# A change to a kernel

A Trainium2 kernel in raw Bass. Each change is traced through the code before it is run; then its result is given, and at the end why.

## The inputs

The reference program's inputs, by name, type and shape:

~~~text
x: float32 [16, 256, 512]
ctx_1024: float32 [16, 256, 256]
fside_BxSx2_0: float32 [16, 256, 2]
g_xattn: float32 [1]
g_ffn: float32 [1]
L0_xattn_Wq: float32 [512, 512]
L0_xattn_Wkv: float32 [256, 1024]
L0_xattn_Wout: float32 [512, 512]
L0_xattn_bout: float32 [512]
L0_ffn_gate_w: float32 [512, 8]
L0_ffn_up_w: float32 [512, 2048]
L0_ffn_down_w: float32 [2048, 512]
L0_ffn_expert_weight: float32 [512, 512]
L0_ffn_ln_gamma: float32 [512]
L0_ffn_ln_beta: float32 [512]
~~~

## The kernel

This version passes the check below. Parts that the changes do not touch are left out, as marked.

~~~python
from contextlib import ExitStack
import numpy as np
import concourse.bass as bass
from concourse import mybir
from concourse.alu_op_type import AluOpType as ALU
F32 = mybir.dt.float32
F32R = mybir.dt.float32r
ACT = mybir.ActivationFunctionType
AX = mybir.AxisListType
P = 128
B, S, D = 16, 256, 512
CD = 256
NH, HD = 32, 16
INTER, NEXP = 2048, 8
EPS = 1e-5
ROPE_BASE = 10000.0
POS = 2
HALF = HD // POS // 2
ANG = POS * HALF
TT = S // P
KC = D // P
CC = CD // P
NT = B * TT
STEPS = NH // 2
GROUPS = NH // 4
SCALE = 1.0 / float(np.sqrt(HD))
MC = INTER // P
BLK = 512
NB = B * S // BLK
UT = BLK // P
INC = 16
Q_PARTS = (0, 1, 0)
K_PARTS = (0, 0, 1)
ROWS_A = 3 * HD
ROWS_B = ROWS_A + 2
STACK_DMAS = 2 * len(Q_PARTS) * 2
PASSES = ((0, 0), (1, 0), (0, 1))
PREP_JOBS = ("K0", "X0", "Q0", "kT0", "qT0", "X1", "Q1", "K1", "qT1", "kT1")
PREP_SPLITS = tuple(job for job in PREP_JOBS if job[0] == "X" or job[1] == "T")
ROPES = tuple(job for job in PREP_JOBS if job[0] in "QK")
MID_JOBS = ("m0", "V0", "V1", "m1")
V_DONE = MID_JOBS.index("V1") + 1
POOL_ORDER = (0, "K0", "Q0", 1, "Q1", "K1")
TAIL_JOBS = ("a00", "a10", "a01", "a11", "aT0", "O0", "aT1", "O1")
LN_AT = (0, 5)
LATE = (0, 0, 0, 0, 0, 0, 0, 0, 0, 0, 0, 0, 0, 0, 0, 0)
SLOTS = {
    (0, 1): ["p:K0"], (1, 0): ["t:a01"], (1, 1): ["p:X0"], (2, 0): ["t:a11"], (2, 1): ["p:Q0<"],
    (3, 0): ["n:m1"], (3, 1): ["p:Q0"], (4, 0): ["t:aT0"], (4, 1): ["p:kT0"], (5, 0): ["p:qT0"],
    (5, 1): ["t:O0<"], (6, 0): ["p:X1"], (6, 1): ["t:O0"], (7, 1): ["p:Q1<"], (8, 0): ["t:aT1"],
    (8, 1): ["p:Q1"], (9, 0): ["m:m0"], (9, 1): ["p:K1"], (10, 0): ["p:qT1"], (10, 1): ["t:O1<"],
    (11, 0): ["p:kT1"], (11, 1): ["t:O1"], (12, 1): ["m:V0"], (13, 0): ["h:a00"], (13, 1): ["m:V1"],
    (14, 0): ["h:a10"],
}
def jobs_of(kinds):
    return [(x[0], x[2:]) for at in sorted(SLOTS) for x in SLOTS[at] if x[0] in kinds and x[-1] != "<"]
assert [x for _, x in jobs_of("p")] == list(PREP_JOBS)
assert jobs_of("th") == [("t", x) for x in TAIL_JOBS[2:]] + [("h", x) for x in TAIL_JOBS[:2]]
assert jobs_of("mn") == [("n", MID_JOBS[-1])] + [("m", x) for x in MID_JOBS[:-1]]
CUT = [x[2:-1] for items in SLOTS.values() for x in items if x[-1] == "<"]
def some(count):
    return not isinstance(count, int) or count > 0
def within(b):
    return not isinstance(b, int) or 0 <= b < B
def flamingo_gated(nc, x, ctxT, posT, g_x, g_f, wq, wkv, wout, bout, gate, up, down, wexp, gamma, beta, out):
    xt_d = x.rearrange("b (t p) d -> (b t) p d", p=P)
    out_d = out.rearrange("b (t p) d -> (b t) p d", p=P)
    ctx_d = ctxT.rearrange("b (c p) s -> b p c s", p=P)
    qk_d = [[[nc.dram_tensor(f"{x}T_{'hl'[part]}_{par}", [D, S], F32, kind="Internal").ap() for part in range(2)]
             for x in "qk"] for par in range(2)]
    x1_d = nc.dram_tensor("x1_scratch", [NT, P, D], F32, kind="Internal").ap()
    with ExitStack() as stack:
        def sem(name):
            return stack.enter_context(nc.semaphore(name))
        def bank(name, shape):
            return stack.enter_context(nc.psum_tensor(name, shape, F32))
        pA = bank("pA", [P, 2, 512])
        pB = bank("pB", [P, 2, 512])
        pO = bank("pO", [P, 512])
        pP = bank("pP", [P, 512])
        pM = bank("pM", [P, 512])
        pT = bank("pT", [P, 512])
        acc = [pA[:, 0, :], pA[:, 1, :], pB[:, 0, :], pB[:, 1, :]]
        pU = [pO[:, :], pP[:, :]]
        pE = pM[:, :]
        pX = pT[:, :]
        def keep(name, shape, dt=F32):
            return stack.enter_context(nc.sbuf_tensor(name, shape, dt))
        ident = keep("ident", [P, P])
        g_att = keep("g_att", [P, 1])
        g_ffn = keep("g_ffn", [P, 1])
        neg_half = keep("neg_half", [P, 1])
        stats = keep("stats", [P, 6])
        meanvar = keep("meanvar", [P, 2])
        var_eps = keep("var_eps", [P, 1])
        rstd = keep("rstd", [P, 1])
        first = ExitStack()
        def sb1(name, shape, dt=F32):
            return first.enter_context(nc.sbuf_tensor(name, shape, dt))
        wq_s = [sb1(f"wq{i}", [P, KC, D], F32R) for i in range(2)]
        wk_s = [sb1(f"wk{i}", [P, CC, D], F32R) for i in range(2)]
        wv_s = [sb1(f"wv{i}", [P, CC, D], F32R) for i in range(2)]
        wo_s = [sb1(f"wo{i}", [P, KC, D], F32R) for i in range(2)]
        st_q = [sb1(f"stq{i}", [P, STEPS, S], F32R) for i in range(2)]
        st_k = [sb1(f"stk{i}", [P, STEPS, S], F32R) for i in range(2)]
        qT = [sb1(f"qT{i}", [P, KC, S], F32R) for i in range(2)]
        kT = [sb1(f"kT{i}", [P, KC, S], F32R) for i in range(2)]
        probs = sb1("probs", [P, 4, 2, TT, S])
        v_s = [sb1(f"v{i}", [P, TT, NH, HD + 1]) for i in range(2)]
        ctx_raw = sb1("ctx_raw", [P, CC, S])
        ctx_s = [[sb1(f"ctx{i}{j}", [P, CC, S], F32R) for j in range(2)] for i in range(2)]
        xin = [sb1(f"xin{i}", [P, D]) for i in range(2)]
        xn = sb1("xn", [P, D])
        xnT = [sb1(f"xnT{i}", [P, KC, P], F32R) for i in range(2)]
        rot = {"Q": sb1("rot_q", [P, D]), "K": sb1("rot_k", [P, D])}
# ... lines 116 to 134 left out
        def sb2(name, shape, dt=F32):
            return second.enter_context(nc.sbuf_tensor(name, shape, dt))
        up_s = [sb2(f"up{i}", [P, KC, INTER], F32R) for i in range(2)]
        dn_s = [sb2(f"dn{i}", [P, MC, D], F32R) for i in range(2)]
        ex_s = [sb2(f"ex{i}", [P, KC, D], F32R) for i in range(2)]
        gt_s = [sb2(f"gt{i}", [P, KC, NEXP], F32R) for i in range(2)]
        gt_raw = sb2("gt_raw", [P, KC, NEXP])
        fT = [[sb2(f"fT{i}{j}", [P, KC, BLK], F32R) for j in range(2)] for i in range(2)]
        relu = [sb2(f"relu{i}", [P, BLK]) for i in range(2)]
        hid = [[sb2(f"hid{i}{j}", [P, BLK], F32R) for j in range(2)] for i in range(2)]
        fx = sb2("fx", [P, D])
        fres = sb2("fres", [P, D])
        y_s = sb2("y_s", [P, UT, D])
        g_gamma = sb2("g_gamma", [P, D])
        g_beta = sb2("g_beta", [P, D])
        gl = sb2("gl", [NEXP, BLK])
        glT = sb2("glT", [P, UT, NEXP])
        top = sb2("top", [P, UT, 8])
        route = [sb2(f"route{i}", [P, UT]) for i in range(2)]
        second.close()
        ident_made = sem("ident_made")
        consts_made = sem("consts_made")
        k_ones = sem("k_ones")
        o_zeroed = sem("o_zeroed")
        passed = sem("passed")
        small_in = sem("small_in")
        w_raw = [sem(f"w_raw{k}") for k in range(4)]
        w_hi = sem("w_hi")
        w_lo = sem("w_lo")
        gates_made = sem("gates_made")
        bias_made = sem("bias_made")
        setup = sem("setup")
        trig = sem("trig")
        tables = sem("tables")
        x_in = [sem(f"x_in{t}") for t in range(2)]
        ctx_in = sem("ctx_in")
        ctx_split = sem("ctx_split")
        st_made = sem("st_made")
        mv_made = sem("mv_made")
        ve_made = sem("ve_made")
        rstd_made = sem("rstd_made")
        xn_made = sem("xn_made")
        p_done = sem("p_done")
        p_taken = sem("p_taken")
        p_hi = sem("p_hi")
        roped = sem("roped")
        turned_out = sem("turned_out")
        st_in = [sem(f"st_in{h}") for h in range(2)]
        a_done = sem("a_done")
        max_done = sem("max_done")
        m_done = sem("m_done")
        m_taken = sem("m_taken")
        m_hi = sem("m_hi")
        m_in = sem("m_in")
        b_done = sem("b_done")
        exp_done = sem("exp_done")
        av_done = sem("av_done")
        av_taken = sem("av_taken")
        t_done = sem("t_done")
        t_taken = sem("t_taken")
        t_hi = sem("t_hi")
        rd_made = sem("rd_made")
        res_in = [sem(f"res_in{t}") for t in range(2)]
        res_made = sem("res_made")
        x1_made = sem("x1_made")
        x1_out = [sem(f"x1_out{t}") for t in range(2)]
        f_small = sem("f_small")
        gb_made = sem("gb_made")
        gt_hi = sem("gt_hi")
        gt_lo = sem("gt_lo")
        fx_in = sem("fx_in")
        fxn_made = sem("fxn_made")
        x_done = sem("x_done")
        x_taken = sem("x_taken")
        x_hi = sem("x_hi")
        top_made = sem("top_made")
        route_made = sem("route_made")
        u_done = sem("u_done")
        relu_made = sem("relu_made")
        hid_hi = sem("hid_hi")
        sq_made = sem("sq_made")
        hid_lo = sem("hid_lo")
        d_done = sem("d_done")
        e_done = sem("e_done")
        e_taken = sem("e_taken")
        y_made = sem("y_made")
        z_made = sem("z_made")
        fres_in = sem("fres_in")
        fin = sem("fin")
        out_made = sem("out_made")
        out_out = [sem(f"out_out{u}") for u in range(UT)]
        chunks = []
# ... lines 227 to 232 left out
        for c in range(KC):
            chunks.append((wout[c * P:(c + 1) * P, :], wo_s, c))
        W1 = len(chunks)
        up_d = up.rearrange("(c p) n -> p c n", p=P)
        ffn_chunks = []
        for m in range(MC):
            ffn_chunks += [("up", m), ("dn", m)]
            if m >= 7 and m < 7 + KC:
                ffn_chunks.append(("ex", m - 7))
        chunk_no = {key: W1 + k for k, key in enumerate(ffn_chunks)}
        w_early = ffn_chunks[:5]
        def w_at(m):
            return ffn_chunks[5 + 3 * m:5 + 3 * (m + 1)]
        def ffn_chunk(key):
            kind, m = key
            if kind == "up":
                return up_d[:, :, m * P:(m + 1) * P], [w[:, :, m * P:(m + 1) * P] for w in up_s]
            if kind == "dn":
                return down[m * P:(m + 1) * P, :], [w[:, m, :] for w in dn_s]
            return wexp[m * P:(m + 1) * P, :], [w[:, m, :] for w in ex_s]
        def raw2(k, key):
            r = y_s[:, k % 4, :]
            return r.rearrange("p (c n) -> p c n", c=KC) if key[0] == "up" else r
        def alone(eng):
            eng.sem_inc(passed, 1)
        block = stack.enter_context(nc.Block())
        def phase1(eng, iteration, ahead=0):
            for i in range(-2, 2):
                iteration(i, i)
            with eng.Fori(0, (B - 4) // 2 - ahead) as trip:
                iteration(2 * trip + 2, 0)
                iteration(2 * trip + 3, 1)
            for i in range(B - 2 - 2 * ahead, B + 1):
                iteration(i, i)
        @block.sync
        def _(sp):
            sp.dma_start(g_att[:], g_x.partition_broadcast(P)).then_inc(small_in, INC)
            sp.dma_start(g_ffn[:], g_f.partition_broadcast(P)).then_inc(small_in, INC)
            sp.dma_start(gbout[:], bout.partition_broadcast(P)).then_inc(small_in, INC)
            sp.dma_start(pos_s, posT).then_inc(small_in, INC)
            for k, (src, _, _) in enumerate(chunks):
                if k >= 4:
                    sp.wait_ge(w_lo, k - 3)
                sp.dma_start(raw1[k % 4], src).then_inc(w_raw[k % 4], INC)
            def load_x(b):
                for t in range(TT):
                    n = b * TT + t
                    if some(n - 1):
                        sp.wait_ge(xn_made, n - 1)
                    alone(sp)
                    sp.dma_start(xin[t][:], xt_d[n]).then_inc(x_in[t], INC)
                if some(b):
                    sp.wait_ge(ctx_split, 2 * b)
                alone(sp)
                sp.dma_start(ctx_raw[:], ctx_d[b]).then_inc(ctx_in, INC)
            def store_turned(b, par):
                sp.wait_ge(p_taken, len(PREP_JOBS) * (b + 1))
                alone(sp)
                if some(b - 1):
                    for half in range(2):
                        sp.wait_ge(st_in[half], INC * STACK_DMAS * (b - 1))
                        alone(sp)
                for dst, src in zip(qk_d[par], (qT, kT)):
                    for part in range(2):
                        sp.dma_start(dst[part].rearrange("(c p) s -> p c s", p=P),
                                     src[part][:].bitcast(F32)).then_inc(turned_out, INC)
            def load_stacks(b, par, half):
                sp.wait_ge(turned_out, 4 * INC * (b + 1))
                alone(sp)
                if some((b - 2) * STEPS + 8 * (half + 1)):
                    sp.wait_ge(b_done, (b - 2) * STEPS + 8 * (half + 1))
                for dst, src, parts in ((st_q[par], qk_d[par][0], Q_PARTS), (st_k[par], qk_d[par][1], K_PARTS)):
                    for r, part in enumerate(parts):
                        heads = src[part].rearrange("(l q d) s -> q d l s", q=2, d=HD)
                        for q in range(2):
                            row = 64 * q + HD * r
                            sp.dma_start(dst[row:row + HD, 8 * half:8 * half + 8, :].bitcast(F32),
                                         heads[q, :, 8 * half:8 * half + 8, :]).then_inc(st_in[half], INC)
            def load_max(b, par, half):
                sp.wait_ge(m_taken, len(MID_JOBS) * b + MID_JOBS.index(f"m{half}") + 1)
                for part in range(2):
                    for q in range(2):
                        row = 64 * q + ROWS_A + part
                        sp.dma_start(st_q[par][row:row + 1, 8 * half:8 * half + 8, :].bitcast(F32),
                                     mT[part][q:NH // 2:2, :].bitcast(F32)).then_inc(m_in, INC)
            def iteration(i, par):
                b2, b1, bt = i + 2, i + 1, i - 1
                def store_x1(t):
                    n = bt * TT + t
                    sp.wait_ge(x1_made, n + 1)
                    alone(sp)
                    sp.dma_start(x1_d[n], xres[t][:]).then_inc(x1_out[t], INC)
                if within(b1):
                    load_stacks(b1, (par + 1) % 2, 1)
                if within(i):
                    load_max(i, par % 2, 1)
                if within(bt):
                    for t in range(TT):
                        n = bt * TT + t
                        if some(bt):
                            sp.wait_ge(x1_out[t], INC * bt)
                        alone(sp)
                        sp.dma_start(xres[t][:], xt_d[n]).then_inc(res_in[t], INC)
                    store_x1(0)
                if within(b1):
                    load_max(b1, (par + 1) % 2, 0)
                if within(i + 3):
                    load_x(i + 3)
                if within(b2):
                    store_turned(b2, par % 2)
                    load_stacks(b2, par % 2, 0)
                if within(bt):
                    store_x1(1)
            load_x(0)
            sp.wait_ge(k_ones, 1)
            phase1(sp, iteration, ahead=1)
            for t in range(TT):
                sp.wait_ge(x1_out[t], INC * B)
            sp.dma_start(g_gamma[:], gamma.partition_broadcast(P)).then_inc(f_small, INC)
            sp.dma_start(g_beta[:], beta.partition_broadcast(P)).then_inc(f_small, INC)
            sp.dma_start(gt_raw[:], gate.rearrange("(c p) e -> p c e", p=P)).then_inc(f_small, INC)
            def load_fx(n):
                if some(n):
                    sp.wait_ge(x_done, x_job(n - 1) + 1)
                alone(sp)
                sp.dma_start(fx[:], x1_d[n]).then_inc(fx_in, INC)
            def x_job(n):
                return (UT + 2) * (n // UT) + n % UT
            def load_w(key):
                k = chunk_no[key]
                sp.wait_ge(w_lo, k - 3)
                sp.dma_start(raw2(k, key), ffn_chunk(key)[0]).then_inc(w_raw[k % 4], INC)
# ... lines 365 to 368 left out
            def next_fx(j, u):
                sp.wait_ge(x_done, (UT + 2) * (j + 1) + u if u else (UT + 2) * j + UT)
                alone(sp)
                sp.dma_start(fx[:], x1_d[(j + 1) * UT + u]).then_inc(fx_in, INC)
            def fblock(j, first_block=False, last=False):
                if not first_block:
                    for u in range(UT):
                        n = (j - 1) * UT + u
                        sp.dma_start(fres[:], x1_d[n]).then_inc(fres_in, INC)
                        sp.wait_ge(out_made, n + 1)
                        alone(sp)
                        sp.dma_start(out_d[n], y_s[:, u, :]).then_inc(out_out[u], INC)
                if first_block:
                    for m in range(MC):
                        if m + 2 in X_AT:
                            next_fx(j, X_AT.index(m + 2))
                        for key in w_at(m):
                            load_w(key)
# ... lines 387 to 398 left out
        def _(pool):
            nc.gpsimd.memset(ident[:], 0.0).then_inc(ident_made, 1)
            nc.gpsimd.memset(neg_half[:], -0.5)
            for i in range(2):
                last = nc.gpsimd.memset(v_s[i][:, :, :, HD:HD + 1], 1.0)
            last.then_inc(consts_made, 1)
            pool.wait_ge(ident_made, 1)
            nc.gpsimd.affine_select(out=ident[:], in_=ident[:], compare_op=ALU.not_equal, fill=1.0, base=0,
                                    pattern=[[-1, P]], channel_multiplier=1).then_inc(ident_made, 1)
            def inv_std(count):
                pool.wait_ge(mv_made, count)
                if some(count - 1):
                    pool.wait_ge(rstd_made, count - 1)
                alone(pool)
                nc.gpsimd.tensor_scalar_add(var_eps[:], meanvar[:, 1:2], EPS).then_inc(ve_made, 1)
                pool.wait_ge(ve_made, count)
                nc.gpsimd.tensor_tensor(rstd[:], var_eps[:], neg_half[:], ALU.pow).then_inc(rstd_made, 1)
            def rope_sum(b, name):
                r = ROPES.index(name)
                pool.wait_ge(p_taken, len(PREP_JOBS) * b + PREP_JOBS.index(name) + 1)
                t1 = rot[name[0]]
                nc.gpsimd.tensor_tensor(t1[:], t1[:], rot2[:], ALU.add).then_inc(roped, 1)
            def split_ctx(b, par):
                pool.wait_ge(ctx_in, INC * (b + 1))
                hi, lo = ctx_s[par]
                if some(b - 1):
                    pool.wait_ge(m_done, len(MID_JOBS) * (b - 2) + V_DONE)
                alone(pool)
                nc.gpsimd.tensor_copy(hi[:], ctx_raw[:]).then_inc(ctx_split, 1)
                pool.wait_ge(ctx_split, 2 * b + 1)
                nc.gpsimd.tensor_tensor(lo[:], ctx_raw[:], hi[:].bitcast(F32), ALU.subtract).then_inc(ctx_split, 1)
# ... lines 430 to 447 left out
            def ffn_inv_std(count):
                inv_std(NT + count)
            def finish_y(j, u, count):
                n = j * UT + u
                ffn_inv_std(count)
                y = y_s[:, u, :]
                pool.wait_ge(z_made, n + 1)
                nc.gpsimd.tensor_tensor(y, y, g_gamma[:], ALU.mult).then_inc(fin, 1)
                pool.wait_ge(fres_in, INC * (n + 1))
                nc.gpsimd.tensor_tensor(fres[:], fres[:], g_beta[:], ALU.add).then_inc(fin, 1)
                pool.wait_ge(fin, 2 * n + 2)
                nc.gpsimd.tensor_tensor(y, y, fres[:], ALU.add).then_inc(out_made, 1)
            for u in range(UT):
                ffn_inv_std(u + 1)
            pool.wait_ge(gb_made, 2)
            def fblock(j, first_block=False, last=False):
                done = 2 * UT * j
                if not first_block:
                    for u in range(UT):
                        finish_y(j - 1, u, done + u + 1)
                if not last:
                    for u in range(UT):
                        ffn_inv_std(done + UT + u + 1)
            fblock(0, first_block=True)
            with pool.Fori(0, (NB - 2) // 2) as trip:
                fblock(2 * trip + 1)
                fblock(2 * trip + 2)
            fblock(NB - 1, last=True)
            for u in range(UT):
                finish_y(NB - 1, u, 2 * UT * NB - UT + u + 1)
        @block.scalar
        def _(act):
            act.wait_ge(setup, 8)
            nc.scalar.activation(sin_a, ang.rearrange("p n a j -> p n (a j)"), ACT.Sin).then_inc(trig, 1)
            nc.scalar.activation(cos_a, turns.rearrange("p n a j -> p n (a j)"), ACT.Sin).then_inc(trig, 1)
            act.wait_ge(small_in, INC * 4)
            nc.scalar.activation(g_att[:], g_att[:], ACT.Tanh).then_inc(gates_made, 1)
            nc.scalar.activation(g_ffn[:], g_ffn[:], ACT.Tanh).then_inc(gates_made, 1)
            for k, (_, dst, c) in enumerate(chunks):
                act.wait_ge(w_raw[k % 4], INC * (k // 4 + 1))
                nc.scalar.copy(dst[0][:, c, :], raw1[k % 4]).then_inc(w_hi, 1)
            def job(kind, name, i, par):
                if kind == "p":
                    b, par = i + 2, par % 2
                    if not within(b) or name not in PREP_SPLITS:
                        return
                    act.wait_ge(p_done, len(PREP_JOBS) * b + PREP_JOBS.index(name) + 1)
                    psum = pP[:, :].rearrange("p (c s) -> p c s", c=KC)
                    t = int(name[-1])
                    if name[0] == "X":
                        nc.scalar.copy(xnT[0][:], psum).then_inc(p_hi, 1)
                        return
                    if some(b):
                        act.wait_ge(turned_out, 4 * INC * b)
                    if name[0] == "q":
                        nc.scalar.mul(qT[0][:, :, t * P:(t + 1) * P], psum, SCALE).then_inc(p_hi, 1)
                    else:
                        nc.scalar.copy(kT[0][:, :, t * P:(t + 1) * P], psum).then_inc(p_hi, 1)
                elif kind in "mn":
                    b = i + 1 if kind == "m" else i
                    par = (par + 1) % 2 if kind == "m" else par % 2
                    if not within(b):
                        return
                    act.wait_ge(m_done, len(MID_JOBS) * b + MID_JOBS.index(name) + 1)
                    k = int(name[-1])
                    if name[0] == "V":
                        if some(b - 1):
                            act.wait_ge(av_done, GROUPS * (b - 1))
                        nc.scalar.copy(v_s[par][:, k, :, 0:HD],
                                       pM[:, :].rearrange("p (h e) -> p h e", h=NH)).then_inc(m_taken, 1)
                    else:
                        if some(2 * b + k):
                            act.wait_ge(m_in, 4 * INC * (2 * b + k))
                        nc.scalar.copy(mT[0][:], pM[0:NH // 2, 0:S]).then_inc(m_hi, 1)
                else:
                    b = i - 1 if kind == "t" else i
                    if not within(b) or name[:2] != "aT":
                        return
                    act.wait_ge(t_done, len(TAIL_JOBS) * b + TAIL_JOBS.index(name) + 1)
                    nc.scalar.copy(aT[0][:], pT[:, :].rearrange("p (c s) -> p c s", c=KC)).then_inc(t_hi, 1)
            def take_av(b, g):
                act.wait_ge(av_done, GROUPS * b + g + 1)
                need = len(TAIL_JOBS) * (b - 1) + (2 if g < GROUPS // 2 else 4)
                if some(need):
                    act.wait_ge(t_done, need)
                nc.scalar.copy(av_s[:, g, :], pO[:, 0:S]).then_inc(av_taken, 1)
            def iteration(i, par):
                for s in range(STEPS):
                    for item in SLOTS.get((s, 0), []):
                        if item[-1] != "<":
                            job(item[0], item[2:], i, par)
                    if within(i):
                        if s >= 2 and s % 2 == 0:
                            take_av(i, s // 2 - 1)
                        act.wait_ge(b_done, STEPS * i + s + 1)
                        if some(GROUPS * i + s // 2 - 1):
                            act.wait_ge(av_done, GROUPS * i + s // 2 - 1)
                        nc.scalar.activation(probs[:, s % 4, :, :, :].rearrange("p a b s -> p a (b s)"),
                                             pB[:, :, :], ACT.Exp).then_inc(exp_done, 1)
# ... lines 547 to 549 left out
                if within(i):
                    take_av(i, GROUPS - 1)
            phase1(act, iteration)
            for t in range(TT):
                act.wait_ge(x1_out[t], INC * B)
            act.wait_ge(f_small, 3 * INC)
            nc.scalar.copy(gt_s[0][:], gt_raw[:]).then_inc(gt_hi, 1)
            def split(key):
                k = chunk_no[key]
                act.wait_ge(w_raw[k % 4], INC * (k // 4 + 1))
                nc.scalar.copy(ffn_chunk(key)[1][0], raw2(k, key)).then_inc(w_hi, 1)
            def turned(j, par, u):
                act.wait_ge(x_done, (UT + 2) * j + u + 1)
                nc.scalar.copy(fT[par][0][:, :, u * P:(u + 1) * P],
                               pX.rearrange("p (c s) -> p c s", c=KC)).then_inc(x_hi, 1)
            def fblock(j, par, first_block=False, last=False):
                for m in range(MC):
                    a = MC * j + m
                    act.wait_ge(u_done, a + 1)
                    if some(a - 1):
                        act.wait_ge(hid_lo, a - 1)
                    nc.scalar.activation(relu[m % 2][:], pU[m % 2], ACT.Relu).then_inc(relu_made, 1)
                    act.wait_ge(relu_made, a + 1)
                    if some(a - 1):
                        act.wait_ge(d_done, a - 1)
                    nc.scalar.activation(hid[m % 2][0][:], relu[m % 2][:], ACT.Square).then_inc(hid_hi, 1)
                    if m == 1:
                        act.wait_ge(x_done, (UT + 2) * j + UT + 1)
                        nc.scalar.copy(gl[:], pX[0:NEXP, :]).then_inc(x_taken, 1)
                    if not last and m in X_AT:
                        turned(j + 1, (par + 1) % 2, X_AT.index(m))
                    if m in E_AT:
                        u = E_AT.index(m)
                        expert_out(j, par, u)
                    if first_block:
                        for key in w_at(m):
                            split(key)
            def expert_out(j, par, u):
                act.wait_ge(e_done, UT * j + u + 1)
                act.wait_ge(route_made, j + 1)
                if isinstance(j, int) and j == 0:
                    act.wait_ge(w_lo, W1 + len(ffn_chunks))
                else:
                    act.wait_ge(out_out[u], INC * j)
                nc.scalar.activation(y_s[:, u, :], pE, ACT.Copy,
                                     scale=route[par % 2][:, u:u + 1]).then_inc(e_taken, 1)
# ... lines 596 to 599 left out
            fblock(0, 0, first_block=True)
            with act.Fori(0, (NB - 2) // 2) as trip:
                fblock(2 * trip + 1, 1)
                fblock(2 * trip + 2, 0)
            fblock(NB - 1, 1, last=True)
        @block.tensor
        def _(pe):
# ... lines 607 to 609 left out
            pe.wait_ge(w_lo, W1)
            def product(dst, lhs, rhs, chunks_, half=None):
                low = chunks_ // 2 if half == 1 else 0
                high = chunks_ // 2 if half == 0 else chunks_
                for c in range(low, high):
                    for a, w in PASSES:
                        last = nc.tensor.matmul(dst, lhs(a, c), rhs(w, c), start=(c == 0 and (a, w) == PASSES[0]),
                                                stop=(c == chunks_ - 1 and (a, w) == PASSES[-1]))
                return last
            def turn(dst, src):
                for c in range(KC):
                    last = nc.tensor.transpose(dst[:, c * P:(c + 1) * P], src(c), ident[:])
                return last
            def job(kind, name, i, par):
                name, half = (name[:-1], 0) if name[-1] == "<" else (name, 1 if name in CUT else None)
                if kind == "p":
                    b, par = i + 2, par % 2
                    if not within(b):
                        return
                    pos = PREP_JOBS.index(name)
                    if half != 1 and some(len(PREP_JOBS) * b + pos):
                        pe.wait_ge(p_taken, len(PREP_JOBS) * b + pos)
                    t = int(name[-1])
                    if name[0] == "X":
                        pe.wait_ge(xn_made, TT * b + t + 1)
                        last = turn(pP, lambda c: xn[:, c * P:(c + 1) * P])
                    elif name[0] == "Q":
                        last = product(pP[:, :], lambda a, c: xnT[a][:, c, :], lambda w, c: wq_s[w][:, c, :], KC,
                                       half)
                    elif name[0] == "K":
                        pe.wait_ge(ctx_split, 2 * b + 2)
                        last = product(pP[:, :], lambda a, c: ctx_s[par][a][:, c, t * P:(t + 1) * P],
                                       lambda w, c: wk_s[w][:, c, :], CC)
                    else:
                        src = rot[name[0].upper()]
                        pe.wait_ge(roped, len(ROPES) * b + ROPES.index(name[0].upper() + name[-1]) + 1)
                        last = turn(pP, lambda c: src[:, c * P:(c + 1) * P])
                    if half != 0:
                        last.then_inc(p_done, 1)
                elif kind in "mn":
                    b = i + 1 if kind == "m" else i
                    par = (par + 1) % 2 if kind == "m" else par % 2
                    if not within(b):
                        return
                    pos = MID_JOBS.index(name)
                    k = int(name[-1])
                    if some(len(MID_JOBS) * b + pos):
                        pe.wait_ge(m_taken, len(MID_JOBS) * b + pos)
                    if name[0] == "V":
                        last = product(pM[:, :], lambda a, c: ctx_s[par][a][:, c, k * P:(k + 1) * P],
# ... lines 660 to 666 left out
                else:
                    b = i - 1 if kind == "t" else i
                    if not within(b):
                        return
                    pos = TAIL_JOBS.index(name)
                    if half != 1 and some(len(TAIL_JOBS) * b + pos):
                        pe.wait_ge(t_taken, len(TAIL_JOBS) * b + pos)
                    if name[:2] == "aT":
                        last = turn(pT, lambda c: attn[int(name[-1])][:, c * P:(c + 1) * P])
                    elif name[0] == "O":
                        last = product(pT[:, :], lambda a, c: aT[a][:, c, :], lambda w, c: wo_s[w][:, c, :], KC,
                                       half)
                    else:
                        t, heads = int(name[1]), int(name[2])
                        pe.wait_ge(av_taken, GROUPS * b + GROUPS // 2 * (heads + 1))
                        last = turn(pT, lambda c: av_s[:, GROUPS // 2 * heads + c, t * P:(t + 1) * P])
                    if half != 0:
                        last.then_inc(t_done, 1)
            def logits_a(b, par, s):
                if s % 8 == 0:
                    pe.wait_ge(st_in[s // 8], INC * STACK_DMAS * (b + 1))
                if some(STEPS * b + s):
                    pe.wait_ge(max_done, STEPS * b + s)
                for t in range(TT):
                    for q in range(2):
                        rows = slice(64 * q, 64 * q + ROWS_A)
                        last = nc.tensor.matmul(pA[:, q, t * S:(t + 1) * S], st_q[par][rows, s, t * P:(t + 1) * P],
                                                st_k[par][rows, s, :], start=True, stop=True)
                last.then_inc(a_done, 1)
            def logits_b(b, par, s):
                if s % 8 == 0:
                    pe.wait_ge(m_in, 4 * INC * (2 * b + s // 8 + 1))
                if some(STEPS * b + s):
                    pe.wait_ge(exp_done, STEPS * b + s)
                for t in range(TT):
                    for q in range(2):
                        rows = slice(64 * q, 64 * q + ROWS_B)
                        last = nc.tensor.matmul(pB[:, q, t * S:(t + 1) * S], st_k[par][rows, s, t * P:(t + 1) * P],
                                                st_q[par][rows, s, :], start=True, stop=True)
                last.then_inc(b_done, 1)
            def times_v(b, par, g):
                pe.wait_ge(exp_done, STEPS * b + 2 * g + 2)
                if g == 0:
                    pe.wait_ge(m_taken, len(MID_JOBS) * b + V_DONE)
                if some(GROUPS * b + g):
                    pe.wait_ge(av_taken, GROUPS * b + g)
                for t in range(TT):
                    for j in range(4):
                        last = nc.tensor.matmul(pO[32 * j:32 * j + HD + 1, 0:S], v_s[par][:, t, 4 * g + j, :],
                                                probs[:, (2 * g + j // 2) % 4, j % 2, t, :],
                                                start=(t == 0), stop=(t == TT - 1))
                last.then_inc(av_done, 1)
# ... lines 719 to 733 left out
            def turned(j, u):
                n = UT * j + u
                pe.wait_ge(fxn_made, n + 1)
                if some((UT + 2) * j + u):
                    pe.wait_ge(x_taken, (UT + 2) * j + u)
                turn(pX, lambda c: fx[:, c * P:(c + 1) * P]).then_inc(x_done, 1)
            def routing(j, par):
                pe.wait_ge(x_taken, (UT + 2) * j + UT)
                product(pX[0:NEXP, :], lambda a, c: gt_s[a][:, c, :], lambda w, c: fT[par][w][:, c, :],
                        KC).then_inc(x_done, 1)
            def routing_turned(j):
                pe.wait_ge(x_taken, (UT + 2) * j + UT + 1)
                alone(pe)
                for u in range(UT):
                    last = nc.tensor.transpose(pX[:, u * NEXP:(u + 1) * NEXP], gl[:, u * P:(u + 1) * P],
                                               ident[0:NEXP, 0:NEXP])
                last.then_inc(x_done, 1)
            def hidden(j, par, m, first_block):
                a = MC * j + m
                if some(a - 1):
                    pe.wait_ge(relu_made, a - 1)
                if m == 0:
                    pe.wait_ge(x_taken, (UT + 2) * j + UT)
                if first_block:
                    pe.wait_ge(w_lo, chunk_no["up", m] + 1)
                product(pU[m % 2], lambda x_, c: up_s[x_][:, c, m * P:(m + 1) * P],
                        lambda w, c: fT[par][w][:, c, :], KC).then_inc(u_done, 1)
            def shared(j, m, first_block):
                a = MC * j + m
                pe.wait_ge(hid_lo, a + 1)
                if m == 0 and some(UT * j):
                    pe.wait_ge(y_made, UT * j)
                if first_block:
                    pe.wait_ge(w_lo, chunk_no["dn", m] + 1)
                for u in range(UT):
                    for k, (x_, w) in enumerate(PASSES):
                        last = nc.tensor.matmul(acc[u], hid[m % 2][x_][:, u * P:(u + 1) * P], dn_s[w][:, m, :],
                                                start=(m == 0 and k == 0), stop=(m == MC - 1 and k == 2))
                last.then_inc(d_done, 1)
            def expert(j, par, u, first_block):
                if first_block:
                    pe.wait_ge(w_lo, chunk_no["ex", KC - 1] + 1)
                if some(UT * j + u):
                    pe.wait_ge(e_taken, UT * j + u)
                product(pE, lambda a, c: fT[par][a][:, c, u * P:(u + 1) * P], lambda w, c: ex_s[w][:, c, :],
                        KC).then_inc(e_done, 1)
            def fblock(j, par, first_block=False, last=False):
                for m in range(MC):
# ... lines 782 to 788 left out
                    if not last and m in X_AT:
                        turned(j + 1, X_AT.index(m))
                    if m in E_AT:
                        expert(j, par, E_AT.index(m), first_block)
                shared(j, MC - 1, first_block)
            for u in range(UT):
# ... lines 795 to 802 left out
        def _(dve):
            nc.vector.memset(pO[:, :], 0.0).then_inc(o_zeroed, 1)
            for i in range(2):
                for r in (32, 96):
                    last = nc.vector.memset(st_k[i][r:r + 32, :, :].bitcast(F32), 1.0)
            last.then_inc(k_ones, 1)
            dve.wait_ge(small_in, INC * 4)
# ... lines 810 to 819 left out
            nc.vector.tensor_scalar(turns, turns, -round_to, None, ALU.add).then_inc(setup, 1)
            for k, part in enumerate((hi_pi, two_pi - hi_pi)):
                dve.wait_ge(setup, 3 + k)
                nc.vector.scalar_tensor_tensor(ang, turns, -part, ang, ALU.mult, ALU.add).then_inc(setup, 1)
            dve.wait_ge(setup, 5)
            pi = float(np.float32(3.1415925))
# ... lines 826 to 836 left out
            nc.vector.tensor_scalar(gbout[:], gbout[:], g_att[:, 0:1], None, ALU.mult).then_inc(bias_made, 1)
            for k, (_, dst, c) in enumerate(chunks):
                dve.wait_ge(w_hi, k + 1)
                nc.vector.tensor_tensor(dst[1][:, c, :], raw1[k % 4], dst[0][:, c, :].bitcast(F32),
                                        ALU.subtract).then_inc(w_lo, 1)
            dve.wait_ge(tables, 1)
            def mean_var(src, count):
                if some(count - 1):
                    dve.wait_ge(mv_made, count - 1)
                nc.vector.bn_stats(stats[:], src).then_inc(st_made, 1)
                dve.wait_ge(st_made, count)
                if some(count - 1):
                    dve.wait_ge(rstd_made, count - 1)
                alone(dve)
                nc.vector.bn_aggr(meanvar[:], stats[:]).then_inc(mv_made, 1)
            def normalise(dst, src, count):
                dve.wait_ge(rstd_made, count)
                return nc.vector.tensor_scalar(dst, src, meanvar[:, 0:1], rstd[:, 0:1], ALU.subtract, ALU.mult)
            def job(kind, name, i, par):
                if kind == "p":
                    b = i + 2
                    if not within(b):
                        return
                    pos = PREP_JOBS.index(name)
                    t = int(name[-1])
                    if name in PREP_SPLITS:
                        dve.wait_ge(p_hi, len(PREP_SPLITS) * b + PREP_SPLITS.index(name) + 1)
                        psum = pP[:, :].rearrange("p (c s) -> p c s", c=KC)
                        if name[0] == "X":
                            op = nc.vector.tensor_tensor(xnT[1][:], psum, xnT[0][:].bitcast(F32), ALU.subtract)
                        else:
                            src, scale = (qT, SCALE) if name[0] == "q" else (kT, 1.0)
                            cut = slice(t * P, (t + 1) * P)
                            op = nc.vector.scalar_tensor_tensor(src[1][:, :, cut], psum, scale,
                                                                src[0][:, :, cut].bitcast(F32),
                                                                ALU.mult, ALU.subtract)
                        op.then_inc(p_taken, 1)
                        return
                    dve.wait_ge(p_done, len(PREP_JOBS) * b + pos + 1)
                    n = TT * b + t
                    xv = pP[:, :].rearrange("p (h k two) -> p h k two", h=NH, two=2)
                    r = ROPES.index(name)
                    def table(a):
                        return a[:, bass.ds(n, 1), :, :].to_broadcast([P, NH, ANG, 2])
                    def view(a):
                        return a[:].rearrange("p (h k two) -> p h k two", h=NH, two=2)
                    nc.vector.tensor_tensor(view(rot[name[0]]), xv, table(cos_t), ALU.mult)
                    if some(len(ROPES) * b + r):
                        dve.wait_ge(roped, len(ROPES) * b + r)
                    nc.vector.tensor_tensor(view(rot2), xv[:, :, :, ::-1], table(sin_t), ALU.mult).then_inc(p_taken, 1)
                elif kind in "mn":
                    b = i + 1 if kind == "m" else i
# ... lines 889 to 893 left out
                else:
# ... lines 895 to 899 left out
                    if name[:2] == "aT":
# ... lines 901 to 903 left out
                        return
                    dve.wait_ge(t_done, len(TAIL_JOBS) * b + pos + 1)
                    if name[0] == "O":
                        n = TT * b + t
# ... lines 908 to 915 left out
                    c = 4 * b + pos
                    nc.vector.reciprocal(rden[:], heads[:, :, HD]).then_inc(rd_made, 1)
                    dve.wait_ge(rd_made, c + 1)
                    nc.vector.tensor_tensor(
# ... lines 920 to 956 left out
            def split(key):
                k = chunk_no[key]
                dve.wait_ge(w_hi, k + 1)
                hi, lo = ffn_chunk(key)[1]
                nc.vector.tensor_tensor(lo, raw2(k, key), hi.bitcast(F32), ALU.subtract).then_inc(w_lo, 1)
            def norm_in(n, count):
                dve.wait_ge(fx_in, INC * (n + 1))
                mean_var(fx[:], NT + count)
                normalise(fx[:], fx[:], NT + count).then_inc(fxn_made, 1)
            def turned(j, par, u):
                dve.wait_ge(x_hi, UT * j + u + 1)
                cut = slice(u * P, (u + 1) * P)
                nc.vector.tensor_tensor(fT[par][1][:, :, cut], pX.rearrange("p (c s) -> p c s", c=KC),
                                        fT[par][0][:, :, cut].bitcast(F32), ALU.subtract).then_inc(x_taken, 1)
            def sum_y(j):
                for u in range(UT):
                    if u == 0:
                        dve.wait_ge(d_done, MC * (j + 1))
                    dve.wait_ge(e_taken, UT * j + u + 1)
                    nc.vector.tensor_tensor(y_s[:, u, :], acc[u], y_s[:, u, :], ALU.add).then_inc(y_made, 1)
            def norm_y(j, u, count):
                n = UT * j + u
                dve.wait_ge(y_made, n + 1)
                mean_var(y_s[:, u, :], NT + count)
                normalise(y_s[:, u, :], y_s[:, u, :], NT + count).then_inc(z_made, 1)
# ... lines 982 to 1028 left out
X_AT = (5, 7, 9, 11)
E_AT = (12, 13, 14, 15)
def kernel(**inputs):
# ... lines 1032 to 1054 left out
    args = [nc.dram_tensor(k, v.shape, mybir.dt.from_np(v.dtype), kind="ExternalInput").ap()
            for k, v in arrays.items()]
    out = nc.dram_tensor("out", (B, S, D), F32, kind="ExternalOutput").ap()
# ... lines 1058 to 1061 left out
~~~

## The check

Each version is built for the chip and then run in the instruction-level simulator with its race detector on. The run must end, and the outputs must be finite and agree with the reference within bounds. A version can fail by a data race, a semaphore race, a deadlock, NaN or inf, wrong values, a read of memory that it has not written, or a refusal by the build. The simulator fills memory that was never written with NaN and refuses most reads of bytes that still belong to an earlier tile.

## Change 1, to the kernel above

~~~diff
--- before.py
+++ after.py
@@ -43,7 +43,7 @@
 POOL_ORDER = (0, "K0", "Q0", 1, "Q1", "K1")
 TAIL_JOBS = ("a00", "a10", "a01", "a11", "aT0", "O0", "aT1", "O1")
 LN_AT = (0, 5)
-LATE = (0, 0, 0, 0, 0, 0, 0, 0, 0, 0, 0, 0, 0, 0, 0, 0)
+LATE = (1, 1, 1, 1, 1, 1, 1, 1, 1, 1, 1, 1, 1, 1, 1, 1)
 SLOTS = {
     (0, 1): ["p:K0"], (1, 0): ["t:a01"], (1, 1): ["p:X0"], (2, 0): ["t:a11"], (2, 1): ["p:Q0<"],
     (3, 0): ["n:m1"], (3, 1): ["p:Q0"], (4, 0): ["t:aT0"], (4, 1): ["p:kT0"], (5, 0): ["p:qT0"],
@@ -66,8 +66,8 @@
     xt_d = x.rearrange("b (t p) d -> (b t) p d", p=P)
     out_d = out.rearrange("b (t p) d -> (b t) p d", p=P)
     ctx_d = ctxT.rearrange("b (c p) s -> b p c s", p=P)
-    qk_d = [[[nc.dram_tensor(f"{x}T_{'hl'[part]}_{par}", [D, S], F32, kind="Internal").ap() for part in range(2)]
-             for x in "qk"] for par in range(2)]
+    qk_d = [[nc.dram_tensor(f"{x}T_scratch{par}", [2, D, S], F32, kind="Internal").ap() for x in "qk"]
+            for par in range(2)]
     x1_d = nc.dram_tensor("x1_scratch", [NT, P, D], F32, kind="Internal").ap()
     with ExitStack() as stack:
         def sem(name):
@@ -178,7 +178,7 @@
         p_taken = sem("p_taken")
         p_hi = sem("p_hi")
         roped = sem("roped")
-        turned_out = sem("turned_out")
+        turned_out = {x: sem(f"turned_out_{x}") for x in "qk"}
         st_in = [sem(f"st_in{h}") for h in range(2)]
         a_done = sem("a_done")
         max_done = sem("max_done")
@@ -286,28 +286,31 @@
                 alone(sp)
                 sp.dma_start(ctx_raw[:], ctx_d[b]).then_inc(ctx_in, INC)
             def store_turned(b, par):
-                sp.wait_ge(p_taken, len(PREP_JOBS) * (b + 1))
-                alone(sp)
                 if some(b - 1):
                     for half in range(2):
                         sp.wait_ge(st_in[half], INC * STACK_DMAS * (b - 1))
                         alone(sp)
-                for dst, src in zip(qk_d[par], (qT, kT)):
+                for dst, src, last_job in zip(qk_d[par], (qT, kT), ("qT1", "kT1")):
+                    sp.wait_ge(p_taken, len(PREP_JOBS) * b + PREP_JOBS.index(last_job) + 1)
+                    alone(sp)
                     for part in range(2):
                         sp.dma_start(dst[part].rearrange("(c p) s -> p c s", p=P),
-                                     src[part][:].bitcast(F32)).then_inc(turned_out, INC)
+                                     src[part][:].bitcast(F32)).then_inc(turned_out[last_job[0]], INC)
             def load_stacks(b, par, half):
-                sp.wait_ge(turned_out, 4 * INC * (b + 1))
-                alone(sp)
                 if some((b - 2) * STEPS + 8 * (half + 1)):
                     sp.wait_ge(b_done, (b - 2) * STEPS + 8 * (half + 1))
-                for dst, src, parts in ((st_q[par], qk_d[par][0], Q_PARTS), (st_k[par], qk_d[par][1], K_PARTS)):
+                    alone(sp)
+                slots = slice(8 * half, 8 * half + 8)
+                for name, dst, src, parts in (("q", st_q[par], qk_d[par][0], Q_PARTS),
+                                              ("k", st_k[par], qk_d[par][1], K_PARTS)):
+                    sp.wait_ge(turned_out[name], 2 * INC * (b + 1))
+                    alone(sp)
                     for r, part in enumerate(parts):
                         heads = src[part].rearrange("(l q d) s -> q d l s", q=2, d=HD)
                         for q in range(2):
                             row = 64 * q + HD * r
-                            sp.dma_start(dst[row:row + HD, 8 * half:8 * half + 8, :].bitcast(F32),
-                                         heads[q, :, 8 * half:8 * half + 8, :]).then_inc(st_in[half], INC)
+                            sp.dma_start(dst[row:row + HD, slots, :].bitcast(F32),
+                                         heads[q, :, slots, :]).then_inc(st_in[half], INC)
             def load_max(b, par, half):
                 sp.wait_ge(m_taken, len(MID_JOBS) * b + MID_JOBS.index(f"m{half}") + 1)
                 for part in range(2):
@@ -498,7 +501,7 @@
                         nc.scalar.copy(xnT[0][:], psum).then_inc(p_hi, 1)
                         return
                     if some(b):
-                        act.wait_ge(turned_out, 4 * INC * b)
+                        act.wait_ge(turned_out[name[0]], 2 * INC * b)
                     if name[0] == "q":
                         nc.scalar.mul(qT[0][:, :, t * P:(t + 1) * P], psum, SCALE).then_inc(p_hi, 1)
                     else:
~~~

### Trace

1. Hunks in order.
 - `LATE`: sixteen 0s become 1s.
 - `qk_d`: four DRAM tensors `[D, S]` per parity become two of `[2, D, S]`.
 - `turned_out`: one semaphore becomes a dict keyed "q" and "k".
 - `store_turned`: the `st_in` waits move first, and the full `p_taken` wait becomes one wait per tensor.
 - `load_stacks`: the `b_done` wait comes first, then one `turned_out[name]` wait before each six DMAs; `slots` names the slice.
 - ACT `job`: waits on `turned_out[name[0]]` at `2 * INC * b`.

2. Shapes. `dst[part]` of `[2, 512, 256]` is `[512, 256]`, as before. `"(c p) s -> p c s"` gives `[128, 4, 256]`, matching `qT[part]`. `"(l q d) s -> q d l s"` with q=2, d=16 gives l=16, and `heads[q, :, slots, :]` is `[16, 8, 256]`, matching `dst[row:row + HD, slots, :]`. Parts 0 and 1 are disjoint contiguous halves. Total bytes are unchanged, and the old names are not needed by `load_stacks` or `store_turned`. The comprehension variable `x` has its own scope, so the input `x` is kept. Legal.

3. Does the q store start before qT is complete? `PREP_JOBS.index("qT1")` is 8, so for b=0 the wait is 9, for b=7 it is 79, for b=15 it is 159. All printed `p_taken` increments come from DVE, one per job in list order. For qT1 DVE waits `p_hi` at the matching `PREP_SPLITS` position, then writes `src[1]`, so ACT's `qT[0]` write is complete too; qT0 (index 4) is earlier. Count 9 therefore covers both halves of both parts. kT1 has index 9, so the k wait is 10(b+1), the old value. Closed by `PREP_JOBS.index(last_job) + 1`.

4. Can a `turned_out` count be met by the wrong DMAs? Each batch adds two DMAs of 16 per name: 32, 64, up to 512. Waits are `2 * INC * (b + 1)` in the loads and `2 * INC * b` in ACT. The DMA page of the Trainium skill warns that two DMAs sharing one semaphore can fill each other's count; a full total with nothing later in flight is sound. The next batch's stores come after `load_stacks(b, par, 0)` in SP program order, and that function waits for both names at 32(b+1). At most one batch's pair per name is in flight, and each wait asks for all of it. Closed.

5. Is qT or kT overwritten while its store reads it? ACT at qT0 of batch b waits q ≥ 32b, all q stores through b-1; kT0 waits k ≥ 32b. `name[0]` is "q" or "k" at that line because X returned above and only PREP_SPLITS enter. DVE's low part follows `p_hi`, itself after that wait. For b=0 the wait is skipped and nothing was stored. Each buffer is guarded by its own semaphore. Closed.

6. Is the scratch overwritten while an older load reads it? `store_turned(b)` waits `st_in[half] >= 192*(b-1)` for both halves, since `STACK_DMAS` is 12. For b=2 that is 192, the loads of batch 0; for b=15 it is 2688, batches 0 to 13. Parity alternates, so batch b-2 is the last user. The question is whether batch b-1's loads could supply part of the count, now that `p_taken` no longer precedes the wait.
 - Half 0: `load_stacks(b-1, 0)` is issued in SP iteration b-3, after `load_max(b-2, 0)` waited on m0 of batch b-2. m0 carries the maxima of the first eight steps, which come from `logits_a`, whose s=0 call waits for `st_in[0] >= 192*(b-1)`. So the old loads had landed before the new ones were issued. The producer of m0 is partly left out (line 660 on), so this rests on what m0 is for.
 - Half 1: for b above 2, `load_stacks(b-1, 1)` first waits `b_done >= 16*(b-2)`, the end of batch b-3. m0 of batch b-2 runs in PE iteration b-3 at slot (9, 0), and `logits_a(b-2, 8)` presumably comes before it in that iteration, with the `st_in[1]` wait. PE being in order, step 15's `logits_b` then implies it. The exact order is in omitted lines 719 to 733.
 Neither argument ever used the old `p_taken` wait, so its move takes no order away.

7. `load_stacks` data order. Before the q DMAs: `b_done` at (b-2)*16 + 8(half+1), then q ≥ 32(b+1). Before the k DMAs: k ≥ 32(b+1) as well. For b=2, half 0, `b_done >= 8`; half 1, 16; for b=0 and 1 the value is not positive and nothing precedes. `some` of an expression with a register returns True, and in the loop b1 starts at 3 and b2 at 4. The k rows 32 to 47 overlap the DVE ones, but `sp.wait_ge(k_ones, 1)` stands before `phase1`. `b_done` for batch b-2 also covers its `logits_a` reads, which feed the maxima used by `logits_b`. Closed.

8. Can the reordered SP waits deadlock? The q store starts earlier than before and nothing is asked before the `p_taken` wait that was not asked in the same function. `st_in` counts concern DMAs already issued. kT1's `p_taken` needs ACT's `turned_out["k"] >= 32b`, the previous batch's stores, already issued; it does not need this batch's q store. `b_done` before `turned_out` in half 0 asks for batch b-2, two batches back, with its loads issued. No cycle on the printed lines.

9. Added waits: each is followed by `alone(sp)`, which increments `passed`; no printed line waits on `passed`. One more semaphore keeps the printed list below the 256 on the core, of which some are reserved.

10. `LATE`: the reader lies in omitted lines (iteration, partly left out). Sixteen entries match `STEPS`; the name suggests that some work of a step comes later. A shift inside a step would leave m0 at slot (9, 0) behind steps 0 to 7, and the semaphore guards travel with `logits_a` and `logits_b`. Any consumer that assumes the early place could stall, which cannot be excluded from the print.

11. Weighing. No printed line yields a fault: the split counts are exact, buffers are guarded per name, and DRAM reuse keeps its `st_in` waits. The riskiest new access is the early q store reading `qT` at nine jobs, closed by `PREP_JOBS.index(last_job) + 1` with DVE's in-order `p_taken`. The remaining doubt is `LATE`, where a stall would be the likely failure. The forecast is a pass.

Verdict before the run: it passes the check (chance of passing: 80 in 100).

### Result

The version passed the check.

## Why change 1 passed

A near version failed with a semaphore race:

~~~text
SemaphoreRace: SP (I-101) waits for semaphore $130 turned_out >= 32, which can be met by SP (I-94) (incremented it to 16), SP (I-95) (incremented it to 32) and also by SP (I-98) (incremented it to 48), SP (I-99) (incremented it to 64): on hardware the wait may pass after either.
~~~

From that version to this one:

~~~diff
--- before.py
+++ after.py
@@ -179,5 +179,5 @@
         p_hi = sem("p_hi")
         roped = sem("roped")
-        turned_out = sem("turned_out")
+        turned_out = {x: sem(f"turned_out_{x}") for x in "qk"}
         st_in = [sem(f"st_in{h}") for h in range(2)]
         a_done = sem("a_done")
@@ -296,5 +296,5 @@
                     for part in range(2):
                         sp.dma_start(dst[part].rearrange("(c p) s -> p c s", p=P),
-                                     src[part][:].bitcast(F32)).then_inc(turned_out, INC)
+                                     src[part][:].bitcast(F32)).then_inc(turned_out[last_job[0]], INC)
             def load_stacks(b, par, half):
                 if some((b - 2) * STEPS + 8 * (half + 1)):
@@ -302,7 +302,7 @@
                     alone(sp)
                 slots = slice(8 * half, 8 * half + 8)
-                for k, (dst, src, parts) in enumerate(((st_q[par], qk_d[par][0], Q_PARTS),
-                                                        (st_k[par], qk_d[par][1], K_PARTS))):
-                    sp.wait_ge(turned_out, 4 * INC * b + 2 * INC * (k + 1))
+                for name, dst, src, parts in (("q", st_q[par], qk_d[par][0], Q_PARTS),
+                                              ("k", st_k[par], qk_d[par][1], K_PARTS)):
+                    sp.wait_ge(turned_out[name], 2 * INC * (b + 1))
                     alone(sp)
                     for r, part in enumerate(parts):
@@ -502,5 +502,5 @@
                         return
                     if some(b):
-                        act.wait_ge(turned_out, 4 * INC * b)
+                        act.wait_ge(turned_out[name[0]], 2 * INC * b)
                     if name[0] == "q":
                         nc.scalar.mul(qT[0][:, :, t * P:(t + 1) * P], psum, SCALE).then_inc(p_hi, 1)
~~~

The riskiest place is the early start of the q loads while the k stores may still be in flight. `store_turned` issues two q stores and then two k stores, and `load_stacks` follows on SP.

The near version kept one `turned_out` and waited at `4 * INC * b + 2 * INC * (k + 1)`. For b=0 and k=0 that is 32. The message lists I-94 and I-95 (to 16, 32) and I-98 and I-99 (to 48, 64), likely the q pair and the k pair. All four are issued before I-101, and no wait orders the k stores after the q increments, so the k stores can help fill 32 while q data is still landing. That is what the message calls a race.

The DMA page of the Trainium skill gives the rule: DMAs in flight that share a semaphore fill each other's count, and only the full increment means the data has landed.

Here `turned_out[last_job[0]]` splits the counter, so `turned_out[name] >= 2 * INC * (b + 1)` asks for every q (or k) increment issued so far. The next batch's stores come only after both waits in `load_stacks(b, par, 0)`. ACT's `2 * INC * b` counts likewise. The kernel before the change shared the semaphore safely, because it waited for the full `4 * INC * (b + 1)`. No chip run is shown.

The trace in hindsight. The forecast was right. Step 4 decided it: two DMAs of 16 per name give 32, 64, up to 512, the wait asks for all of them, and the next pair comes only after both waits; this is what the near version lacked for q. Step 3's counts recompute (9, 79, 159), as do step 6's 192 and 2688. Step 6, half 0, rested on what m0 is for, and half 1 on a PE order in left-out lines; step 10 guessed at `LATE` from its name. The pass settles these doubts for the simulator only: no reuse race and no stall from sixteen 1s. On a chip, not run.

To carry over. When a wait for a whole group of DMAs is cut into waits for parts of it, check that every DMA already issued on that semaphore is counted in the awaited total or ordered after the increments that are counted; otherwise each part needs its own semaphore or such an order.
